# A change to a kernel

A Trainium2 kernel in raw Bass. Each change is traced through the code before it is run; then its result is given, and at the end why.

## The inputs

From the reference program:

~~~python
kernel_name = 'mk_adj_ffn_d4_adj_r2_65ee2d'
~~~

The reference program's inputs, by name, type and shape:

~~~text
x: float32 [16, 512, 128]
adj: float32 [512, 512]
L0_gnn_Wg0: float32 [128, 128]
L0_gnn_bg0: float32 [128]
L0_gnn_Wg1: float32 [128, 128]
L0_gnn_bg1: float32 [128]
L0_gnn_Wih: float32 [4, 512, 128]
L0_gnn_Whh: float32 [4, 512, 128]
L0_gnn_bih: float32 [4, 512]
L0_gnn_bhh: float32 [4, 512]
L0_ffn_Wg: float32 [8, 128]
L0_ffn_bg: float32 [8]
L0_ffn_W1: float32 [8, 512, 128]
L0_ffn_b1: float32 [8, 512]
L0_ffn_W2: float32 [8, 128, 512]
L0_ffn_b2: float32 [8, 128]
L1_gnn_alpha_train: float32 [512]
L1_gnn_w: float32 [128, 128]
L1_gnn_d: float32 [128]
L1_gnn_fc_in_w: float32 [128, 128]
L1_gnn_fc_in_b: float32 [128]
L1_ffn_Wr: float32 [128, 8]
L1_ffn_br: float32 [8]
L1_ffn_W1: float32 [8, 128, 256]
L1_ffn_b1: float32 [8, 256]
L1_ffn_W2: float32 [8, 256, 128]
L1_ffn_b2: float32 [8, 128]
L1_ffn_gamma: float32 [128]
L1_ffn_beta: float32 [128]
L2_gnn_W1: float32 [128, 128]
L2_gnn_b1: float32 [128]
L2_gnn_W2: float32 [128, 128]
L2_gnn_b2: float32 [128]
L2_ffn_Wg: float32 [128, 8]
L2_ffn_bg: float32 [8]
L2_ffn_bias: float32 [8]
L2_ffn_W1: float32 [8, 128, 256]
L2_ffn_b1: float32 [8, 256]
L2_ffn_W2: float32 [8, 256, 128]
L2_ffn_b2: float32 [8, 128]
L3_gnn_W_lin: float32 [128, 128]
L3_gnn_W_val: float32 [128, 128]
L3_gnn_a: float32 [4, 32]
L3_gnn_W_out: float32 [128, 128]
L3_gnn_src: int32 [256]
L3_gnn_dst: int32 [256]
L3_ffn_gamma: float32 [128]
L3_ffn_beta: float32 [128]
L3_ffn_Wr: float32 [128, 8]
L3_ffn_br: float32 [8]
L3_ffn_W1: float32 [8, 128, 256]
L3_ffn_b1: float32 [8, 256]
L3_ffn_W2: float32 [8, 256, 128]
L3_ffn_b2: float32 [8, 128]
~~~

## The kernel

This version passes the check below. Parts that the changes do not touch are left out, as marked.

~~~python
import math
from contextlib import ExitStack
import concourse.bass as bass
import numpy as np
from concourse import mybir
F32 = mybir.dt.float32
BF16 = mybir.dt.bfloat16
ALU = mybir.AluOpType
ACT = mybir.ActivationFunctionType
AX = mybir.AxisListType
P = 128
N = 512
NB = N // P
# ... lines 14 to 26 left out
                def _(sp):
                    for s in self.held:
                        sp.sem_clear(s)
        self.stack.close()
class Count:
    def __init__(self):
        self.n = 0
    def next(self):
        self.n += 1
        return self.n
    def restart(self):
        self.n = 0
def constants(nc, sb, C):
    C.ident = sb("ident", [P, P])
    C.ones = sb("ones", [P, P])
    C.zero = sb("zero", [P, 1])
    C.lneps = sb("lneps", [P, 1])
    with Signals(nc) as signal:
        made = signal("const_made")
        with nc.Block() as block:
            @block.gpsimd
            def _(pool):
                nc.gpsimd.memset(C.ident[:, :], 0.0).then_inc(made, 1)
                nc.gpsimd.memset(C.ones[:, :], 1.0).then_inc(made, 1)
                nc.gpsimd.memset(C.zero[:, :], 0.0).then_inc(made, 1)
                nc.gpsimd.memset(C.lneps[:, :], 1e-5).then_inc(made, 1)
                pool.wait_ge(made, 4)
                nc.gpsimd.affine_select(out=C.ident[:, :], in_=C.ident[:, :], compare_op=ALU.not_equal, fill=1.0,
                                        base=0, pattern=[[-1, P]], channel_multiplier=1).then_inc(made, 1)
def tridiagonalize(nc, C, adj_d, adjT_d, V, G, ER, DR, also, beside):
    PW = 16
    PAIR = 2 * PW
    EDGE = N + 2
    with ExitStack() as ctx:
        def sb(name, shape, dt=F32):
            return ctx.enter_context(nc.sbuf_tensor("h_" + name, shape, dt))
        signal = ctx.enter_context(Signals(nc))
        def sem(name):
            return signal("h_" + name)
# ... lines 66 to 68 left out
        masks = sb("masks", [P, NB, 2, EDGE])
# ... lines 70 to 86 left out
        ja, jb, jc, jd = (sb(k, [P, NB + 1]) for k in ("ja", "jb", "jc", "jd"))
# ... lines 88 to 93 left out
        part = sb("part", [P, 4])
# ... lines 95 to 98 left out
        M = ctx.enter_context(nc.psum_tensor("h_M", [P, NB, N], F32))
# ... lines 100 to 107 left out
        loaded, made, ch, also_in = sem("loaded"), sem("masks_made"), sem("chain"), sem("also_in")
# ... lines 109 to 118 left out
        def split_order(ph, kinds=3):
            L = NB - ph
# ... lines 121 to 138 left out
        with nc.Block() as block:
            @block.sync
            def _(sp):
                sp.dma_start(A[:, :, 0:N], adj_d).then_inc(loaded, 16)
                sp.dma_start(AT[:, :, :], adjT_d).then_inc(loaded, 16)
                for dst, src in also:
                    sp.dma_start(dst, src).then_inc(also_in, 16)
                sp.wait_ge(also_in, 16 * len(also))
            @block.gpsimd
            def _(pool):
# ... lines 149 to 154 left out
                nc.gpsimd.affine_select(out=eye[:, :, :], in_=eye[:, :, :], compare_op=ALU.not_equal, fill=1.0, base=0,
                                        pattern=[[P, NB], [-1, N]], channel_multiplier=1).then_inc(made, 1)
                nc.gpsimd.affine_select(out=masks[:, :, 0, :], in_=masks[:, :, 0, :], compare_op=ALU.not_equal, fill=1.0,
                                        base=-1, pattern=[[P, NB], [-1, EDGE]], channel_multiplier=1).then_inc(made, 1)
                for m, off in ((1, 1),):
                    nc.gpsimd.affine_select(out=masks[:, :, m, :], in_=masks[:, :, m, :], compare_op=ALU.is_ge, fill=1.0,
                                            base=off, pattern=[[-P, NB], [1, EDGE]],
                                            channel_multiplier=-1).then_inc(made, 1)
            @block.scalar
            def _(act):
                act.wait_ge(root_in, 1)
                act.sem_clear(root_in)
                nc.scalar.activation(root[:, :], deg[:, :], ACT.Sqrt).then_inc(root_out, 1)
                act.wait_ge(row_out, 1)
                act.sem_clear(row_out)
                nc.scalar.activation(rowS[:, :], bcast[:, :], ACT.Copy).then_inc(row_sb, 1)
                split_parts(act, 0)
            @block.tensor
            def _(pe):
                pe.wait_ge(diag_in, 1)
                pe.sem_clear(diag_in)
                nc.tensor.matmul(bcast[:, :], C.ones[:, :], diag[:, :, :].rearrange("p b m -> p (b m)"),
                                 start=True, stop=True).then_inc(row_out, 1)
# ... lines 178 to 239 left out
        for ph in range(NB):
# ... lines 241 to 245 left out
            with nc.Block() as block:
                @block.sync
                def _(sp):
                    if ph == 0:
                        side.fetch(sp)
                    else:
                        side.store(sp, ph)
                @block.gpsimd
                def _(pool):
                    if ph > 0:
                        side.pool(pool, ph)
                @block.vector
                def _(dve):
                    V_ = nc.vector
                    dve.sem_clear(ch)
                    two = lambda ap: ap.unsqueeze(2).broadcast_to([P, L, 2])
# ... lines 262 to 632 left out
            def _(pe):
                pe.wait_ge(diag_in, 1)
                pe.sem_clear(diag_in)
                nc.tensor.matmul(bcast[:, :], C.ones[:, :], diag[:, :, :].rearrange("p b m -> p (b m)"), start=True,
                                 stop=True).then_inc(row_out, 1)
def eigenvectors(nc, C, G, ER, DR, V, U, UT, begin, beside):
# ... lines 639 to 643 left out
    HALF = N // 2
# ... lines 645 to 647 left out
    with ExitStack() as zctx:
        def keep(name, shape, dt=F32):
            return zctx.enter_context(nc.sbuf_tensor("e_" + name, shape, dt))
        signal = zctx.enter_context(Signals(nc))
        def sem(name):
            return signal("e_" + name)
        made, ch, root_in, root_out = sem("made"), sem("chain"), sem("root_in"), sem("root_out")
# ... lines 655 to 660 left out
        with ExitStack() as fctx:
            side = begin(fctx)
            def sb(name, shape, dt=F32):
                return fctx.enter_context(nc.sbuf_tensor("e_" + name, shape, dt))
            rad, t2, jrow = sb("rad0", [P, N]), sb("t20", [P, N]), sb("jrow", [P, N])
            stepi = sb("stepi", [P, NB, NS])
            X, u, CNT = sb("X", [P, W]), sb("u", [P, 2, W]), sb("CNT", [P, W])
# ... lines 668 to 670 left out
            XD = [sb("XD%d" % b, [P, CH, 2, W]) for b in range(2)]
# ... lines 672 to 680 left out
            less = XD[0][:, :, :, :].rearrange("p k h w -> p (k h) w")
# ... lines 682 to 760 left out
            with nc.Block() as block:
                @block.sync
                def _(sp):
                    side.fetch(sp)
                @block.vector
                def _(dve):
# ... lines 767 to 775 left out
                    def count_below(rnd):
# ... lines 777 to 781 left out
                        for chunk in range(CHUNKS):
                            m = rnd * CHUNKS + chunk
                            b = m % 2
                            B, S = PB[b], scal[b]
# ... lines 786 to 844 left out
                        V_.scalar_tensor_tensor(u[:, 0, :], u[:, 0, :], 0.0, u[:, 1, :], ALU.is_gt, ALU.subtract).then_inc(ch, 1)
# ... lines 846 to 848 left out
                        V_.tensor_tensor(u[:, 0, :], u[:, 0, :], ends[:, 1, 0, :], ALU.subtract).then_inc(ch, 1)
# ... lines 850 to 862 left out
                    for part in range(N // JS):
                        js = slice(part * JS, (part + 1) * JS)
                        V_.tensor_tensor(less, CNT[:, :].unsqueeze(1).broadcast_to([P, JS, W]),
                                         jrow[:, js].unsqueeze(2).broadcast_to([P, JS, W]), ALU.is_le).then_inc(ch, 1)
                        side.add(dve, CHUNKS * SLOTS + 2 * part)
                        dve.wait_ge(ch, done.next())
                        V_.tensor_reduce(t1[:, js], less, AX.X, ALU.add).then_inc(ch, 1)
                        side.add(dve, CHUNKS * SLOTS + 2 * part + 1)
# ... lines 871 to 873 left out
                    for jb in range(NB):
                        V_.scalar_tensor_tensor(picked, points[:, jb * P:(jb + 1) * P], 1.0, C.ident[:, :], ALU.mult, ALU.mult,
                                                accum_out=q4[:, jb:jb + 1]).then_inc(ch, 1)
# ... lines 877 to 882 left out
                    for rnd in range(1, ROUNDS):
# ... lines 884 to 888 left out
                        V_.tensor_tensor(X3, X3, LO[:, :].unsqueeze(2).broadcast_to([P, NB, NS]), ALU.add).then_inc(ch, 1)
# ... lines 890 to 892 left out
                        V_.tensor_tensor(X3, CNT3, J[:, :].unsqueeze(2).broadcast_to([P, NB, NS]), ALU.is_le).then_inc(ch, 1)
# ... lines 894 to 964 left out
        Z = zctx.enter_context(nc.sbuf_tensor("e_Z", [P, NB, N], F32))
        with ExitStack() as ctx:
            def sb(name, shape, dt=F32):
                return ctx.enter_context(nc.sbuf_tensor("e_" + name, shape, dt))
# ... lines 969 to 973 left out
            EB = EE[:, 1, :]
            g1, g2 = sb("g1", [P, NB, N]), sb("g2", [P, NB, N])
            def s3(name, m=N // LEAF):
                return ctx.enter_context(nc.sbuf_tensor("s_" + name, [P, NB, m], F32))
# ... lines 978 to 981 left out
            side = beside(ctx, Z, g1, g2)
            with nc.Block() as block:
                @block.sync
                def _(sp):
                    side.fetch(sp)
                @block.tensor
                def _(pe):
                    side.tensor(pe)
                @block.scalar
                def _(act):
                    act.wait_ge(root_in, 1)
                    nc.scalar.activation(t1[:, :], t1[:, :], ACT.Sqrt).then_inc(root_out, 1)
                    side.scalar(act)
                    act.wait_ge(root_in, 2)
                    nc.scalar.activation(LO[:, :], LO[:, :], ACT.Sqrt).then_inc(root_out, 1)
                @block.vector
                def _(dve):
                    V_ = nc.vector
                    done = Count()
# ... lines 1001 to 1020 left out
                    V_.tensor_tensor(V[:, :, :], V[:, :, :], G[:, :].unsqueeze(1).broadcast_to([P, NB, N]), ALU.mult).then_inc(ch, 1)
# ... lines 1022 to 1030 left out
                    halves = (slice(0, NB), slice(NB, 2 * NB))
                    held = lambda ap: ap.unsqueeze(2).broadcast_to([P, CH, NB])
                    shift = LAM[:, :].unsqueeze(1).broadcast_to([P, CH, NB])
                    def diagonals(chunk):
# ... lines 1035 to 1037 left out
                        for h, d in zip(halves, (D[:, at:at + CH], back)):
                            V_.tensor_tensor(dn[chunk % 2][:, :, h], held(d), shift, ALU.subtract).then_inc(ch, 1)
# ... lines 1040 to 1042 left out
                    two = lambda ap: ap.rearrange("p (h j) -> p h j", h=2)
                    for n in range(N):
# ... lines 1045 to 1048 left out
                        V_.scalar_tensor_tensor(two(t8[:, :]), two(before), 1e20, EE[:, :, n:n + 1].broadcast_to([P, 2, NB]),
# ... lines 1050 to 1066 left out
                    for jb in range(NB):
                        V_.scalar_tensor_tensor(g1[:, jb, :], D[:, :], LAM[:, jb:jb + 1], fwd[:, jb, :], ALU.subtract,
                                                ALU.subtract).then_inc(ch, 1)
# ... lines 1070 to 1072 left out
                    V_.tensor_tensor(g1[:, :, :], bwd, g1[:, :, :], ALU.subtract).then_inc(ch, 1)
# ... lines 1074 to 1081 left out
                    for jb in range(NB):
                        V_.tensor_scalar(g1[:, jb, :], g1[:, jb, :], q4[:, jb:jb + 1], 1e4, ALU.is_gt, ALU.mult).then_inc(ch, 1)
                        side.tick()
                        dve.wait_ge(ch, done.next())
                        V_.tensor_tensor(g1[:, jb, :], g1[:, jb, :], pos[:, :], ALU.add).then_inc(ch, 1)
# ... lines 1087 to 1094 left out
                    for jb in range(NB):
                        V_.tensor_scalar(t1[:, :], pos[:, :], q4[:, jb:jb + 1], None, ALU.is_equal).then_inc(ch, 1)
# ... lines 1097 to 1101 left out
                        V_.scalar_tensor_tensor(t2[:, 1:N], ES[:, 0:N - 1], -1.0, R[:, N - 2::-1, NB + jb], ALU.mult, ALU.mult).then_inc(ch, 1)
                        side.tick()
                        dve.wait_ge(ch, done.next())
                        V_.tensor_tensor_scan(Z[:, jb, :], t2[:, :], t1[:, :], 0.0, ALU.mult, ALU.add).then_inc(ch, 1)
                        side.tick()
                        dve.wait_ge(ch, done.next())
                        V_.scalar_tensor_tensor(t2[:, :], ES[:, :], -1.0, R[:, :, jb], ALU.mult, ALU.mult).then_inc(ch, 1)
                        side.tick()
                        dve.wait_ge(ch, done.next())
                        V_.tensor_tensor_scan(g2[:, jb, ::-1], t2[:, ::-1], t1[:, ::-1], 0.0, ALU.mult, ALU.add).then_inc(ch, 1)
                        side.tick()
                        dve.wait_ge(ch, done.next())
                        V_.tensor_tensor(Z[:, jb, :], Z[:, jb, :], g2[:, jb, :], ALU.add).then_inc(ch, 1)
                        side.tick()
                        dve.wait_ge(ch, done.next())
                        V_.tensor_tensor(Z[:, jb, :], Z[:, jb, :], t1[:, :], ALU.subtract).then_inc(ch, 1)
                        side.tick()
                        dve.wait_ge(ch, done.next())
                        V_.scalar_tensor_tensor(t1[:, :], Z[:, jb, :], 1.0, Z[:, jb, :], ALU.mult, ALU.mult,
                                                     accum_out=q4[:, jb:jb + 1]).then_inc(ch, 1)
# ... lines 1122 to 1144 left out
                    for jb in range(NB):
                        V_.tensor_scalar(Z[:, jb, :], Z[:, jb, :], q4[:, jb:jb + 1], None, ALU.mult).then_inc(ch, 1)
# ... lines 1147 to 1150 left out
                    V_.tensor_tensor(g1[:, :, :], Z[:, :, :], Z[:, :, :], ALU.mult).then_inc(ch, 1)
# ... lines 1152 to 1167 left out
                    while size < N:
# ... lines 1169 to 1171 left out
                        mb = mass[:, :, 0:2 * m].rearrange("p j (s h) -> p j s h", h=2)[:, :, :, 1]
                        sa = sg[:, :, 0:2 * m].rearrange("p j (s h) -> p j s h", h=2)[:, :, :, 0]
                        sbb = sg[:, :, 0:2 * m].rearrange("p j (s h) -> p j s h", h=2)[:, :, :, 1]
                        z4 = Z[:, :, :].rearrange("p j (s w) -> p j s w", w=2 * size)
                        e3 = ES[:, :].rearrange("p (s w) -> p s w", w=2 * size)
                        for jb in range(NB):
                            V_.tensor_copy(be[:, jb, 0:m], e3[:, :, size - 1]).then_inc(ch, 1)
# ... lines 1179 to 1197 left out
                        V_.tensor_tensor(T(host), ma, mb, ALU.is_ge).then_inc(ch, 1)
                        dve.wait_ge(ch, done.next())
                        V_.tensor_tensor(T(a2), T(va), T(vb), ALU.subtract).then_inc(ch, 1)
# ... lines 1201 to 1207 left out
                        V_.tensor_tensor(T(mh), ma, mb, ALU.max).then_inc(ch, 1)
# ... lines 1209 to 1227 left out
                        V_.tensor_tensor(T(mx), ma, mb, ALU.mult).then_inc(ch, 1)
# ... lines 1229 to 1249 left out
                        V_.tensor_tensor(T(x1), sa, sbb, ALU.subtract).then_inc(ch, 1)
# ... lines 1251 to 1255 left out
                        V_.tensor_tensor(T(x1), T(x1), T(st), ALU.subtract).then_inc(ch, 1)
                        dve.wait_ge(ch, done.next())
                        V_.tensor_tensor(T(x1), T(x1), T(k1), ALU.mult).then_inc(ch, 1)
                        dve.wait_ge(ch, done.next())
                        V_.tensor_tensor(T(st), T(st), T(x1), ALU.add).then_inc(ch, 1)
                        dve.wait_ge(ch, done.next())
                        V_.tensor_tensor(T(mx), ma, mb, ALU.add).then_inc(ch, 1)
                        dve.wait_ge(ch, done.next())
                        V_.tensor_copy(mass[:, :, 0:m], T(mx)).then_inc(ch, 1)
                        dve.wait_ge(ch, done.next())
                        V_.tensor_copy(sg[:, :, 0:m], T(st)).then_inc(ch, 1)
                        dve.wait_ge(ch, done.next())
                        size *= 2
                    for jb in range(NB):
                        V_.tensor_scalar(Z[:, jb, :], Z[:, jb, :], sg[:, jb, 0:1], None, ALU.mult).then_inc(ch, 1)
                        dve.wait_ge(ch, done.next())
                    side.finish()
                    dve.wait_ge(side.added, B)
                    dve.wait_ge(ch, done.n)
                    dve.sem_clear(ch)
        with ExitStack() as ctx:
            def sb(name, shape, dt=F32):
                return ctx.enter_context(nc.sbuf_tensor("q_" + name, shape, dt))
            signal = ctx.enter_context(Signals(nc))
            def sem(name):
# ... lines 1281 to 1388 stand in the diff
def flat(ap):
    return ap.rearrange("p a b -> p (a b)")
def load(nc, C, pairs, name="x"):
    with Signals(nc) as signal:
        done = signal(name + "_weights_in")
        with nc.Block() as block:
            @block.sync
            def _(sp):
                for dst, src in pairs:
                    sp.dma_start(dst, src).then_inc(done, 16)
                sp.wait_ge(done, 16 * len(pairs))
                sp.sem_clear(done)
def statistics(nc, C, signal, src, mean, rstd, name, pairs=()):
    with ExitStack() as ctx:
        st = ctx.enter_context(nc.sbuf_tensor(name + "_ln_st", [P, T, 6], F32))
        a = ctx.enter_context(nc.sbuf_tensor(name + "_ln_a", [P, T], F32))
        b = ctx.enter_context(nc.sbuf_tensor(name + "_ln_b", [P, T], F32))
        v = ctx.enter_context(nc.sbuf_tensor(name + "_ln_v", [P, T], F32))
        sd = ctx.enter_context(nc.sbuf_tensor(name + "_ln_sd", [P, T], F32))
        ch, var_in, sd_out = signal(name + "_ln_chain"), signal(name + "_ln_var"), signal(name + "_ln_sd_out")
        weights_in = signal(name + "_weights_in")
        with nc.Block() as block:
            if pairs:
                @block.sync
                def _(sp):
                    for dst, dram in pairs:
                        sp.dma_start(dst, dram).then_inc(weights_in, 16)
                    sp.wait_ge(weights_in, 16 * len(pairs))
            @block.vector
            def _(dve):
# ... lines 1419 to 1425 left out
                done = Count()
# ... lines 1427 to 1429 left out
                V_.tensor_tensor(b[:, :], me, mo, ALU.subtract).then_inc(ch, 1)
# ... lines 1431 to 1457 left out
            def _(act):
                act.wait_ge(var_in, 1)
                act.sem_clear(var_in)
                nc.scalar.activation(sd[:, :], v[:, :], ACT.Sqrt).then_inc(sd_out, 1)
def normalize(nc, dve, ch, done, dst, X, mean, rstd, tile0, n):
    for k in range(n):
        ins = nc.vector.tensor_scalar(dst[:, k, :], X[:, ds(tile0 + k, 1), :].rearrange("p o d -> p (o d)"),
                                      mean[:, ds(tile0 + k, 1)], rstd[:, ds(tile0 + k, 1)], ALU.subtract, ALU.mult)
    return ins
def top2(nc, dve, ch, done, LG, RI, n, rows, W, want_exp):
    V_ = nc.vector
    m, d, r, w1 = W["m"], W["d"], W["r"], W["w1"]
    o1, o2, l2, cb = W["o1"], W["o2"], W["l2"], W["cb"]
    bc = lambda t: t.unsqueeze(2).broadcast_to([rows, n, E])
    ri = RI[0:rows, :].unsqueeze(1).broadcast_to([rows, n, E])
# ... lines 1473 to 1494 left out
    V_.tensor_tensor(w1, d, m, ALU.subtract).then_inc(ch, 1)
# ... lines 1496 to 1509 left out
class Dense:
# ... lines 1511 to 1513 left out
        self.nc, self.X, self.hs, self.spill = nc, X, hs, spill
        self.slots = B * E * (F // P)
        self.FC = F // P
        def sb(nm, shape, dt=F32):
            return stack.enter_context(nc.sbuf_tensor(f"{name}_{nm}", shape, dt))
        signal = stack.enter_context(Signals(nc))
        def sem(nm):
            return signal(f"{name}_{nm}")
# ... lines 1522 to 1529 left out
    def front(self, C, w, name):
        nc, X, CB, spill = self.nc, self.X, self.CB, self.spill
        with ExitStack() as ctx:
            def sb(nm, shape, dt=F32):
                return ctx.enter_context(nc.sbuf_tensor(f"{name}_{nm}", shape, dt))
            signal = ctx.enter_context(Signals(nc))
            def sem(nm):
                return signal(f"{name}_{nm}")
# ... lines 1538 to 1555 left out
            with nc.Block() as block:
                @block.gpsimd
                def _(pool):
                    nc.gpsimd.memset(B2[:, :, :], 0.0).then_inc(ri_made, 1)
                    nc.gpsimd.iota(RI[:, :], pattern=[[-1, E]], base=E, channel_multiplier=0,
                                   allow_small_or_imprecise_dtypes=True).then_inc(ri_made, 1)
                    pool.wait_ge(ri_made, 2)
# ... lines 1563 to 1566 left out
            with nc.Block() as block:
                @block.sync
                def _(sp):
                    for g in range(B):
                        sp.wait_ge(xt_full, g + 1)
                        sp.dma_start(spill[g], xts[:, g % 4, :]).then_inc(spilled[g % 4], 16)
                    for b in range(4):
                        sp.wait_ge(spilled[b], 16 * B // 4)
                @block.vector
                def _(dve):
                    V_ = nc.vector
                    done = Count()
# ... lines 1579 to 1583 left out
                    V_.tensor_tensor(LG[:, :, :], lp[:, :].rearrange("p (t e) -> p t e", e=E),
                                     br[:, :].unsqueeze(1).broadcast_to([P, T, E]), ALU.add).then_inc(ch, 1)
# ... lines 1586 to 1597 left out
                def _(act):
                    for g in range(B):
# ... lines 1600 to 1603 left out
                        nc.scalar.copy(xts[:, g % 4, :], tp[:, g % 2, :]).then_inc(xt_full, 1)
# ... lines 1605 to 1607 left out
                    nc.scalar.copy(CT[:, :, :], cp[:, :, :]).then_inc(ct_in, 1)
                @block.tensor
                def _(pe):
                    for g in range(B + 1):
                        if g < B:
# ... lines 1613 to 1615 left out
                            for k in range(GT):
                                ins = nc.tensor.transpose(tp[:, g % 2, k * P:(k + 1) * P], XG[:, g % 2, k, :], C.ident[:, :])
# ... lines 1618 to 1626 left out
                    for q in range(T // TB):
                        ins = nc.tensor.transpose(cp[:, q, :], CB[:, q * TB:(q + 1) * TB, :].rearrange("p t e -> p (t e)"), C.ident[:, :])
# ... lines 1629 to 1680 left out
def all_experts(nc, C, signal, X, XT, W1, W2, b1, b2, CB, name, F, func):
    NU, UC = E * F // 256, 2
    GT = 4
    with ExitStack() as bctx:
        def sb(nm, shape, dt=F32):
            return bctx.enter_context(nc.sbuf_tensor(f"{name}_{nm}", shape, dt))
        def sem(nm):
            return signal(f"{name}_{nm}")
# ... lines 1689 to 1698 left out
        with nc.Block() as block:
            @block.tensor
            def _(pe):
                pe.sem_inc(y_free, 2)
                with pe.Fori(0, B) as g:
                    rows_t = XT[:, ds(g, 1), :].rearrange("p o s -> p (o s)")
                    def up(u):
# ... lines 1706 to 1719 left out
                    up(0)
                    for u in range(NU):
                        if u + 1 < NU:
                            up(u + 1)
                        if u == 0:
                            pe.wait_ge(cg_full, 1)
                            pe.sem_inc(cg_full, -1)
                            for k in range(GT):
                                ins = nc.tensor.transpose(cp[:, k * P:(k + 1) * P], CG[:, k * E:(k + 1) * E], C.ident[:, :])
# ... lines 1729 to 1737 left out
            def _(act):
                nc.scalar.activation(CT[:, 0:1], b2[:, 0:1], func).then_inc(warm, 1)
                act.wait_ge(warm, 1)
                with act.Fori(0, B) as g:
                    for u in range(NU):
# ... lines 1743 to 1747 left out
                        if u == 0:
                            act.wait_ge(cp_full, 1)
                            act.sem_inc(cp_full, -1)
                            nc.scalar.copy(CT[:, :], cp[:, :]).then_inc(ct_full, 1)
            @block.vector
            def _(dve):
                V_ = nc.vector
                with dve.Fori(0, B) as g:
                    done = Count()
# ... lines 1757 to 1779 left out
def chosen_experts(nc, C, signal, X, XT, XG, mean, rstd, w, b2, CBT, BS, index, share, YB, name, F, func):
    GT, FC, BUF = 4, F // P, 3
    with ExitStack() as bctx:
        def sb(nm, shape, dt=F32):
            return bctx.enter_context(nc.sbuf_tensor(f"{name}_{nm}", shape, dt))
        def sem(nm):
            return signal(f"{name}_{nm}")
# ... lines 1787 to 1796 left out
        with nc.Block() as block:
            @block.sync
            def _(sp):
                for g in range(B):
                    k = g % BUF
                    if g >= BUF:
                        sp.wait_ge(y_full, 2 * (g - BUF) + 2)
                    for c in range(2):
                        e = sp.value_load(index[0:1, c, g:g + 1], min_val=0, max_val=E - 1)
                        sp.dma_start(S1[:, k, c, :], w["W1"][:, ds(e, 1), :].rearrange("p o f -> p (o f)")).then_inc(weights_in[k], 16)
                        sp.dma_start(S2[:, k, c, :], w["W2"][:, ds(e * FC, FC), :].rearrange("p f d -> p (f d)")).then_inc(weights_in[k], 16)
            @block.tensor
            def _(pe):
                for g in range(B):
                    k, a = g % BUF, g % 2
                    pe.wait_ge(weights_in[k], 64 * (g // BUF + 1))
                    for c in range(2):
                        for f in range(FC):
                            nc.tensor.matmul(hp[:, c, f, :], S1[:, k, c, f * P:(f + 1) * P], XT[:, g, :], start=True,
# ... lines 1816 to 1818 left out
                    nc.tensor.matmul(bp[:, a, 0:D], CBT[:, g:g + 1].broadcast_to([E, P]), b2[:, :], start=True, stop=True).then_inc(bp_full, 1)
# ... lines 1820 to 1855 left out
def experts(nc, C, X, w, name, F, func, by_batch=False, affine=False, post=False):
    GT = 4
    with ExitStack() as ctx:
        def sb(nm, shape, dt=F32):
            return ctx.enter_context(nc.sbuf_tensor(f"{name}_{nm}", shape, dt))
        signal = ctx.enter_context(Signals(nc))
        def sem(nm):
            return signal(f"{name}_{nm}")
# ... lines 1864 to 1872 left out
        XT = sb("XT", [P, B, S])
# ... lines 1874 to 1943 left out
                def _(act):
                    with act.Fori(0, B // 2) as i:
                        for b in range(2):
                            act.wait_ge(tp_full[b], 1)
                            act.sem_inc(tp_full[b], -1)
                            ins = nc.scalar.copy(XT[:, ds(i * 2 + b, 1), :].rearrange("p o s -> p (o s)"), tp[:, b, :])
                            ins.then_inc(xg_free[b], 1)
                            if not by_batch:
                                nc.scalar.copy(xts[:, b, :], tp[:, b, :]).then_inc(xt_full[b], 1)
# ... lines 1953 to 1977 left out
                    def _(pool):
                        nc.gpsimd.iota(RI[:, :], pattern=[[-1, E]], base=E, channel_multiplier=0,
                                       allow_small_or_imprecise_dtypes=True).then_inc(made, 1)
                        if by_batch:
                            nc.gpsimd.memset(bdm[:, :, :], 0.0).then_inc(made, 1)
                            pool.wait_ge(made, 2)
                            nc.gpsimd.affine_select(out=bdm[:, :, :], in_=bdm[:, :, :], compare_op=ALU.not_equal, fill=1.0,
                                                    base=0, pattern=[[-1, B], [0, E]], channel_multiplier=1).then_inc(made, 1)
                    @block.scalar
                    def _(act):
                        for _ in range(2 if by_batch else 0):
                            act.wait_ge(exp_in, 1)
                            act.sem_clear(exp_in)
                            nc.scalar.activation(ex[:, 0, :], ex[:, 0, :], ACT.Exp).then_inc(exp_out, 1)
                        act.wait_ge(exp_in, 1)
                        act.sem_clear(exp_in)
                        nc.scalar.activation(W["d"], W["w1"], ACT.Exp).then_inc(exp_out, 1)
# ... lines 1995 to 2125 left out
class Graph:
# ... lines 2127 to 2130 left out
    def __init__(self, nc, C, stack, banks, X, w, adjT_d, spill, name="g0"):
        self.nc, self.C, self.X, self.w, self.adjT_d, self.spill, self.banks = nc, C, X, w, adjT_d, spill, banks
        def sb(nm, shape, dt=F32):
            return stack.enter_context(nc.sbuf_tensor(f"{name}e_{nm}", shape, dt))
        signal = stack.enter_context(Signals(nc))
        def sem(nm):
            return signal(f"{name}e_{nm}")
        self.AT = sb("AT", [P, NB, N])
        self.W0, self.W1, self.b0, self.b1 = sb("W0", [P, D]), sb("W1", [P, D]), sb("b0", [1, D]), sb("b1", [P, D])
        self.XG, self.G, self.H, self.Y, self.HL = (sb(k, [P, S]) for k in ("XG", "G", "H", "Y", "HL"))
# ... lines 2141 to 2148 left out
        self.done = Count()
# ... lines 2150 to 2152 left out
        at = slot - self.FIRST
# ... lines 2154 to 2158 left out
        i, at = divmod(slot - self.LEAD, self.EACH)
# ... lines 2160 to 2174 left out
        kind, i, at = self.stage(slot)
# ... lines 2176 to 2203 left out
    def pool(self, pool, ph):
# ... lines 2205 to 2207 left out
        for i in range(B):
            if i + 1 < B and self.phase(self.slot_of("ax", i) // 2) == ph:
                self.rows(pool, i + 1)
            if self.phase(self.slot_of("y", i) // 2 + 1) == ph:
                pool.wait_ge(self.y_in, i + 1)
                Y = self.Y[:, :].rearrange("p (n d) -> p n d", d=D)
                self.nc.gpsimd.tensor_tensor(Y, Y, self.b1[:, :].unsqueeze(1).broadcast_to([P, NB, D]), ALU.add).then_inc(self.y1_in, 1)
    def deviations(self, pool):
        G_, ch, done = self.nc.gpsimd, self.pch, self.done
# ... lines 2217 to 2275 left out
        nc, C, AT, bank = self.nc, self.C, self.AT, lambda i: self.banks[i % 2]
        kind, i, at = self.stage(slot)
# ... lines 2278 to 2316 left out
def diffusion_lstm(nc, C, X, w, held, name="g0"):
    with ExitStack() as ctx:
        def sb(nm, shape, dt=F32):
            return ctx.enter_context(nc.sbuf_tensor(f"{name}_{nm}", shape, dt))
        signal = ctx.enter_context(Signals(nc))
        def sem(nm):
            return signal(f"{name}_{nm}")
# ... lines 2324 to 2328 left out
        PG = [ctx.enter_context(nc.psum_tensor(f"{name}_PG{st}", [P, 4, S], F32)) for st in range(2)]
# ... lines 2330 to 2457 left out
class Ode:
    STEPS = 8
    TURN = 29
    def __init__(self, nc, C, stack, X, w, adj_d, U, UT, Z, g1, g2, name="g1"):
        self.nc, self.C, self.X = nc, C, X
        def sb(nm, shape, dt=F32):
            return stack.enter_context(nc.sbuf_tensor(f"{name}_{nm}", shape, dt))
        signal = stack.enter_context(Signals(nc))
        def sem(nm):
            return signal(f"{name}_{nm}")
# ... lines 2468 to 2492 left out
        self.x_full, self.ty_out, self.y_in, self.q_out, self.u_in = (sem(k) for k in ("x_full", "ty_out", "y_in", "q_out", "u_in"))
        self.v_out, self.v_in, self.h_out, self.hs_in, self.added = (sem(k) for k in ("v_out", "v_in", "h_out", "hs_in", "added"))
        self.done = Count()
# ... lines 2496 to 2500 left out
        V_, ch, done, C = self.nc.vector, self.ch, self.done, self.C
# ... lines 2502 to 2553 left out
        V_, ch, done, C, STEPS = self.nc.vector, self.ch, self.done, self.C, self.STEPS
# ... lines 2555 to 2568 left out
        made = {}
# ... lines 2570 to 2603 left out
        for turn in range(-1, B + 1):
# ... lines 2605 to 2635 left out
        for _ in self.work:
            pass
    def scalar(self, act):
# ... lines 2639 to 2643 left out
        for out, made, full in ((self.L1T, self.l1t_out, self.l1t_in), (self.L2T, self.l2t_out, self.l2t_in),
                                (self.L3T, self.l3t_out, self.l3t_in), (self.L3, self.l3_out, self.l3_in),
                                (self.L6T, self.l6t_out, self.l6t_in)):
# ... lines 2647 to 2649 left out
        wide = lambda t: t.rearrange("p (n d) -> p n d", d=D)
# ... lines 2651 to 2667 left out
        nc, C, R, Fr, Gm, Q, TY, PR, XG, YT = self.nc, self.C, self.R, self.Fr, self.Gm, self.Q, self.TY, self.PR, self.XG, self.YT
# ... lines 2669 to 2719 left out
        for turn, g in enumerate(range(-1, B)):
# ... lines 2721 to 2752 left out
def spectral(nc, C, X, w, name="g2"):
    with ExitStack() as ctx:
        def sb(nm, shape, dt=F32):
            return ctx.enter_context(nc.sbuf_tensor(f"{name}_{nm}", shape, dt))
        signal = ctx.enter_context(Signals(nc))
        def sem(nm):
            return signal(f"{name}_{nm}")
        U, UT = C.U, C.UT
# ... lines 2761 to 2844 left out
def attention(nc, C, X, w, adj_d, name="g3"):
    NE, EB, HD, HW = 256, 2, 4, 32
    BH = B * HD
    with ExitStack() as ctx:
        def sb(nm, shape, dt=F32):
            return ctx.enter_context(nc.sbuf_tensor(f"{name}_{nm}", shape, dt))
        signal = ctx.enter_context(Signals(nc))
        def sem(nm):
            return signal(f"{name}_{nm}")
# ... lines 2854 to 2872 left out
        ch, made, pe_ok, ln_ok = sem("ch"), sem("made"), sem("pe_ok"), sem("ln_ok")
# ... lines 2874 to 2876 left out
        VT = sb("VT", [P, EB, B, D])
# ... lines 2878 to 2883 left out
                def _(pool):
                    for t, pat, cm in ((node, [[P, NB]], 1), (pos, [[1, N]], 0), (eid, [[P, EB]], 1)):
                        nc.gpsimd.iota(t[:, :], pattern=pat, base=0, channel_multiplier=cm, allow_small_or_imprecise_dtypes=True).then_inc(made, 1)
# ... lines 2887 to 2938 left out
                def _(act):
                    act.wait_ge(ln_ok, 1)
                    nc.scalar.activation(lna[:, :], a0[:, :], ACT.Ln, bias=tiny[:, 0:1]).then_inc(ln_ok, 1)
                @block.tensor
                def _(pe):
                    pe.wait_ge(pe_ok, 1)
                    for e in range(EB):
                        for r in range(NB):
                            nc.tensor.matmul(PR[:, e, :], OS[:, r, e * P:(e + 1) * P], A[:, r, :], start=(r == 0), stop=(r == NB - 1))
                    for e in range(EB):
                        for f in range(EB):
                            ins = nc.tensor.transpose(PX[:, 0, f * NE + e * P:f * NE + (e + 1) * P], NX[:, 0, e, f * P:(f + 1) * P], C.ident[:, :])
                    ins.then_inc(made, 1)
# ... lines 2952 to 3091 left out
                def _(act):
                    act.wait_ge(less_in, 1)
                    nc.scalar.activation(EE[:, :, :], EE[:, :, :], ACT.Exp).then_inc(exp_out, 1)
# ... lines 3095 to 3138 left out
                def _(act):
                    for g in range(B):
                        act.wait_ge(yt_made, g + 1)
                        if g >= 2:
                            act.wait_ge(po_made, g - 1)
                        nc.scalar.copy(YT[:, g % 2, :], PY[:, g % 2, :]).then_inc(yt_full, 1)
def program(nc, d, out):
# ... lines 3146 to 3148 left out
    with ExitStack() as ctx:
        def sb(name, shape, dt=F32):
            return ctx.enter_context(nc.sbuf_tensor(name, shape, dt))
        constants(nc, sb, C)
        C.U, C.UT = sb("U", [P, NB, N]), sb("UT", [P, NB, N])
        X = sb("X", [P, T, D])
        with ExitStack() as ectx:
            V, G, ER, DR = (ectx.enter_context(nc.sbuf_tensor("t_" + k, s, F32)) for k, s in
# ... lines 3157 to 3176 left out
            def _(sp):
                sp.dma_start(out, X[:, :, :]).then_inc(stored, 16)
                sp.wait_ge(stored, 16)
# ... lines 3180 to 3228 left out
~~~

## The check

Each version is built for the chip and then run in the instruction-level simulator with its race detector on. The run must end, and the outputs must be finite and agree with the reference within bounds. A version can fail by a data race, a semaphore race, a deadlock, NaN or inf, wrong values, a read of memory that it has not written, or a refusal by the build. The simulator fills memory that was never written with NaN and refuses most reads of bytes that still belong to an earlier tile.

## Change 1, to the kernel above

~~~diff
--- before.py
+++ after.py
@@ -1281,108 +1281,154 @@
                 return signal("q_" + name)
             PT = ctx.enter_context(nc.psum_tensor("q_PT", [P, NB, N], F32))
             PG = ctx.enter_context(nc.psum_tensor("q_PG", [P, 4, N], F32))
-            VT, M = sb("VT", [P, N]), sb("M", [P, N])
-            Y = sb("Y", [P, N])
-            pw, pwT, XT = sb("pw", [P, 2, NB, P]), sb("pwT", [P, 2, NB, P]), sb("XT", [P, 2, NB, P])
+            HALF, SQ = NB // 2, 6
+            WIDE = HALF * P
+            M, WT, VT = sb("M", [P, N]), sb("WT", [P, NB, N]), Z
+            PW, X = sb("PW", [P, 2, 2, 2 * WIDE]), sb("X", [P, 2, WIDE])
             up, lw = sb("up", [P, P]), sb("lw", [P, P])
-            pe_done, v_done, made = sem("pe_done"), sem("v_done"), sem("made")
-            SQ = 6
+            masks, gram_out, z_out, u_in, pw_out, pw_in = (sem(k) for k in ("masks", "gram_out", "z_out", "u_in", "pw_out", "pw_in"))
+            x_out, x_in, vt_out, vt_in, wt_out, wt_in = (sem(k) for k in ("x_out", "x_in", "vt_out", "vt_in", "wt_out", "wt_in"))
+            m_out, m_in, d_out, u_less, ut_out = (sem(k) for k in ("m_out", "m_in", "d_out", "u_less", "ut_out"))
+            u_dve = sem("u_dve")
+            wt_dve = sem("wt_dve")
+            powers_in = lambda r, h: 2 * (h + 1) if r == 0 else 4 + 2 * (r - 1) + h + 1
+            two = lambda ap: ap.rearrange("p (n m) -> p n m", n=HALF)
             with nc.Block() as block:
                 @block.gpsimd
                 def _(pool):
                     nc.gpsimd.affine_select(out=up[:, :], in_=C.ones[:, :], compare_op=ALU.is_gt, fill=0.0, base=0,
-                                            pattern=[[1, P]], channel_multiplier=-1).then_inc(made, 1)
+                                            pattern=[[1, P]], channel_multiplier=-1).then_inc(masks, 1)
                     nc.gpsimd.affine_select(out=lw[:, :], in_=C.ones[:, :], compare_op=ALU.is_gt, fill=0.0, base=0,
-                                            pattern=[[-1, P]], channel_multiplier=1).then_inc(made, 1)
+                                            pattern=[[-1, P]], channel_multiplier=1).then_inc(masks, 1)
                 @block.tensor
                 def _(pe):
-                    turn = Count()
-                    for jb in range(NB):
-                        for ib in range(NB):
+                    for h in range(2):
+                        for i in range(HALF):
+                            ks = slice((h * HALF + i) * P, (h * HALF + i + 1) * P)
+                            for ib in range(NB):
+                                ins = nc.tensor.matmul(PG[:, h, i * P:(i + 1) * P], V[:, ib, ks], V[:, ib, ks], start=(ib == 0),
+                                                       stop=(ib == NB - 1))
+                        ins.then_inc(gram_out, 1)
+                    for ib in range(NB):
+                        for jb in range(NB):
                             ins = nc.tensor.transpose(PT[:, ib, jb * P:(jb + 1) * P], Z[:, jb, ib * P:(ib + 1) * P], C.ident[:, :])
-                    ins.then_inc(pe_done, 1)
-                    pe.wait_ge(v_done, turn.next())
-                    for pn in range(NB):
-                        ks = slice(pn * P, (pn + 1) * P)
-                        for ib in range(NB):
-                            ins = nc.tensor.matmul(PG[:, 0, ks], V[:, ib, ks], V[:, ib, ks], start=(ib == 0), stop=(ib == NB - 1))
-                    ins.then_inc(pe_done, 1)
-                    pe.wait_ge(v_done, turn.next())
+                        ins.then_inc(z_out, 1)
                     for r in range(SQ):
                         a, b = r % 2, (r + 1) % 2
-                        for pn in range(NB):
-                            ks = slice(pn * P, (pn + 1) * P)
-                            nc.tensor.matmul(PG[:, 0, ks], pwT[:, a, pn, :], pw[:, a, pn, :], start=True, stop=True)
-                            ins = nc.tensor.matmul(PG[:, 1, ks], pw[:, a, pn, :], pwT[:, a, pn, :], start=True, stop=True)
-                        ins.then_inc(pe_done, 1)
-                        pe.wait_ge(v_done, turn.next())
-                        for pn in range(NB):
-                            ins = nc.tensor.matmul(PG[:, 3, pn * P:(pn + 1) * P], pw[:, b, pn, :], XT[:, a, pn, :], start=True, stop=True)
-                        ins.then_inc(pe_done, 1)
-                        pe.wait_ge(v_done, turn.next())
+                        for h in range(2):
+                            pe.wait_ge(pw_in, powers_in(r, h))
+                            for i in range(HALF):
+                                pw, pwT = PW[:, a, h, i * P:(i + 1) * P], PW[:, a, h, WIDE + i * P:WIDE + (i + 1) * P]
+                                if r < SQ - 1:
+                                    nc.tensor.matmul(PG[:, h, i * P:(i + 1) * P], pwT, pw, start=True, stop=True)
+                                ins = nc.tensor.matmul(PG[:, h, WIDE + i * P:WIDE + (i + 1) * P], pw, pwT, start=True, stop=True)
+                            ins.then_inc(pw_out, 1)
+                        if 1 <= r <= NB:
+                            pn = r - 1
+                            if pn < HALF:
+                                pe.wait_ge(u_in, pn + 1)
+                            else:
+                                pe.wait_ge(u_dve, pn - HALF + 1)
+                            for ib in range(NB):
+                                ins = nc.tensor.transpose(PT[:, pn, ib * P:(ib + 1) * P], V[:, ib, pn * P:(pn + 1) * P], C.ident[:, :])
+                            ins.then_inc(vt_out, 1)
+                        for h in range(2):
+                            pe.wait_ge(pw_in, powers_in(r + 1, h))
+                            pe.wait_ge(x_in, 2 * r + h + 1)
+                            for i in range(HALF):
+                                ins = nc.tensor.matmul(PG[:, 2 + h, i * P:(i + 1) * P], PW[:, b, h, WIDE + i * P:WIDE + (i + 1) * P],
+                                                       X[:, h, i * P:(i + 1) * P], start=True, stop=True)
+                            ins.then_inc(x_out, 1)
+                    pe.wait_ge(vt_in, NB)
+                    pe.wait_ge(x_in, 2 * SQ + 2)
                     for pn in range(NB - 1, -1, -1):
+                        nc.tensor.matmul(PT[:, pn, :], X[:, pn // HALF, (pn % HALF) * P:(pn % HALF + 1) * P], VT[:, pn, :], start=True,
+                                         stop=True).then_inc(wt_out, 1)
+                    for turn, pn in enumerate(range(NB - 1, -1, -1)):
                         ks = slice(pn * P, (pn + 1) * P)
-                        for ib in range(NB):
-                            nc.tensor.transpose(PG[:, 1, ib * P:(ib + 1) * P], V[:, ib, ks], C.ident[:, :])
-                        for ib in range(NB):
-                            ins = nc.tensor.matmul(PG[:, 2, :], V[:, ib, ks], U[:, ib, :], start=(ib == 0), stop=(ib == NB - 1))
-                        ins.then_inc(pe_done, 1)
-                        pe.wait_ge(v_done, turn.next())
-                        nc.tensor.matmul(PG[:, 2, :], XT[:, SQ % 2, pn, :], M[:, :], start=True, stop=True).then_inc(pe_done, 1)
-                        pe.wait_ge(v_done, turn.next())
-                        for ib in range(NB):
-                            ins = nc.tensor.matmul(PT[:, ib, :], VT[:, ib * P:(ib + 1) * P], Y[:, :], start=True, stop=True)
-                        ins.then_inc(pe_done, 1)
-                        pe.wait_ge(v_done, turn.next())
-                    for mb in range(NB):
-                        for ib in range(NB):
-                            ins = nc.tensor.transpose(PT[:, mb, ib * P:(ib + 1) * P], U[:, ib, mb * P:(mb + 1) * P], C.ident[:, :])
-                    ins.then_inc(pe_done, 1)
-                    pe.wait_ge(v_done, turn.next())
+                        for c in range(2):
+                            cs = slice(c * WIDE, (c + 1) * WIDE)
+                            if turn > 0:
+                                pe.wait_ge(u_less, 2 * (turn - 1) + c + 1)
+                            for ib in range(NB):
+                                ins = nc.tensor.matmul(PG[:, c, 0:WIDE], V[:, ib, ks], U[:, ib, cs], start=(ib == 0), stop=(ib == NB - 1))
+                            ins.then_inc(m_out, 1)
+                        if turn == 0:
+                            pe.wait_ge(wt_in, 1)
+                            pe.wait_ge(wt_dve, NB - 1)
+                        for c in range(2):
+                            pe.wait_ge(m_in, 2 * turn + c + 1)
+                            for ib in range(NB):
+                                at = (ib % 2) * WIDE
+                                ins = nc.tensor.matmul(PT[:, 2 * c + ib // 2, at:at + WIDE], WT[:, pn, ib * P:(ib + 1) * P],
+                                                       M[:, c * WIDE:(c + 1) * WIDE], start=True, stop=True)
+                            ins.then_inc(d_out, 1)
+                    for c in range(2):
+                        pe.wait_ge(u_less, 2 * (NB - 1) + c + 1)
+                        for mb in (2 * c, 2 * c + 1):
+                            for ib in range(NB):
+                                ins = nc.tensor.transpose(PG[:, (mb + 2) % NB, ib * P:(ib + 1) * P], U[:, ib, mb * P:(mb + 1) * P],
+                                                          C.ident[:, :])
+                            ins.then_inc(ut_out, 1)
+                @block.scalar
+                def _(act):
+                    for ib in range(HALF):
+                        act.wait_ge(z_out, ib + 1)
+                        nc.scalar.copy(U[:, ib, :], PT[:, ib, :]).then_inc(u_in, 1)
+                    for r in range(SQ):
+                        b = (r + 1) % 2
+                        part = slice(0 if r < SQ - 1 else WIDE, 2 * WIDE)
+                        for h in range(2):
+                            act.wait_ge(pw_out, 2 * r + h + 1)
+                            nc.scalar.copy(PW[:, b, h, part], PG[:, h, part]).then_inc(pw_in, 1)
+                        if 1 <= r <= NB:
+                            act.wait_ge(vt_out, r)
+                            nc.scalar.copy(VT[:, r - 1, :], PT[:, r - 1, :]).then_inc(vt_in, 1)
+                    act.wait_ge(wt_out, 1)
+                    nc.scalar.copy(WT[:, NB - 1, :], PT[:, NB - 1, :]).then_inc(wt_in, 1)
+                    for k in range(2 * NB):
+                        act.wait_ge(m_out, k + 1)
+                        c = k % 2
+                        nc.scalar.copy(M[:, c * WIDE:(c + 1) * WIDE], PG[:, c, 0:WIDE]).then_inc(m_in, 1)
+                    for mb in (0, 2):
+                        act.wait_ge(ut_out, mb + 1)
+                        nc.scalar.copy(UT[:, mb, :], PG[:, (mb + 2) % NB, :]).then_inc(u_in, 1)
+                    act.wait_ge(u_in, HALF + 2)
                 @block.vector
                 def _(dve):
                     V_ = nc.vector
-                    done, t = Count(), Count()
-                    mids = Count()
-                    mids.n = 2
-                    dve.wait_ge(made, 2)
-                    dve.wait_ge(pe_done, t.next())
-                    V_.tensor_copy(U[:, :, :], PT[:, :, :]).then_inc(v_done, 1)
-                    dve.wait_ge(v_done, done.next())
-                    gram = PG[:, 0, :].rearrange("p (n m) -> p n m", n=NB)
-                    wide = lambda m: m[:, :].unsqueeze(1).broadcast_to([P, NB, P])
-                    dve.wait_ge(pe_done, t.next())
-                    V_.tensor_tensor(pw[:, 0], gram, wide(up), ALU.mult).then_inc(made, 1)
-                    mids.next()
-                    V_.tensor_tensor(pwT[:, 0], gram, wide(lw), ALU.mult).then_inc(made, 1)
-                    dve.wait_ge(made, mids.next())
-                    V_.tensor_tensor(XT[:, 0], wide(C.ident), pwT[:, 0], ALU.subtract).then_inc(v_done, 1)
-                    dve.wait_ge(v_done, done.next())
+                    wide = lambda m: m[:, :].unsqueeze(1).broadcast_to([P, HALF, P])
+                    dve.wait_ge(masks, 2)
+                    for h in range(2):
+                        gram = two(PG[:, h, 0:WIDE])
+                        dve.wait_ge(gram_out, h + 1)
+                        V_.tensor_tensor(two(PW[:, 0, h, 0:WIDE]), gram, wide(up), ALU.mult).then_inc(pw_in, 1)
+                        V_.tensor_tensor(two(PW[:, 0, h, WIDE:2 * WIDE]), gram, wide(lw), ALU.mult).then_inc(pw_in, 1)
+                        dve.wait_ge(pw_in, 2 * h + 1)
+                        V_.tensor_tensor(two(X[:, h, :]), wide(C.ident), two(PW[:, 0, h, 0:WIDE]), ALU.subtract).then_inc(x_in, 1)
+                    for ib in range(HALF, NB):
+                        dve.wait_ge(z_out, ib + 1)
+                        V_.tensor_copy(U[:, ib, :], PT[:, ib, :]).then_inc(u_dve, 1)
                     for r in range(SQ):
-                        a, b = r % 2, (r + 1) % 2
-                        dve.wait_ge(pe_done, t.next())
-                        V_.tensor_copy(pw[:, b], gram).then_inc(made, 1)
-                        dve.wait_ge(made, mids.next())
-                        V_.tensor_copy(pwT[:, b], PG[:, 1, :].rearrange("p (n m) -> p n m", n=NB)).then_inc(v_done, 1)
-                        done.next()
-                        dve.wait_ge(pe_done, t.next())
-                        V_.tensor_tensor(XT[:, b], XT[:, a], PG[:, 3, :].rearrange("p (n m) -> p n m", n=NB), ALU.add).then_inc(v_done, 1)
-                        dve.wait_ge(v_done, done.next())
-                    for pn in range(NB - 1, -1, -1):
-                        dve.wait_ge(pe_done, t.next())
-                        V_.tensor_copy(VT[:, :], PG[:, 1, :]).then_inc(made, 1)
-                        dve.wait_ge(made, mids.next())
-                        V_.tensor_copy(M[:, :], PG[:, 2, :]).then_inc(v_done, 1)
-                        dve.wait_ge(v_done, done.next())
-                        dve.wait_ge(pe_done, t.next())
-                        V_.tensor_copy(Y[:, :], PG[:, 2, :]).then_inc(v_done, 1)
-                        dve.wait_ge(v_done, done.next())
-                        dve.wait_ge(pe_done, t.next())
-                        V_.tensor_tensor(U[:, :, :], U[:, :, :], PT[:, :, :], ALU.subtract).then_inc(v_done, 1)
-                        dve.wait_ge(v_done, done.next())
-                    dve.wait_ge(pe_done, t.next())
-                    V_.tensor_copy(UT[:, :, :], PT[:, :, :]).then_inc(v_done, 1)
-                    dve.wait_ge(v_done, done.next())
+                        for h in range(2):
+                            dve.wait_ge(x_out, 2 * r + h + 1)
+                            dve.wait_ge(x_in, 2 * r + h + 1)
+                            V_.tensor_tensor(X[:, h, :], X[:, h, :], PG[:, 2 + h, 0:WIDE], ALU.add).then_inc(x_in, 1)
+                    for k, pn in enumerate(range(NB - 2, -1, -1)):
+                        dve.wait_ge(wt_out, k + 2)
+                        V_.tensor_copy(WT[:, pn, :], PT[:, pn, :]).then_inc(wt_dve, 1)
+                    for k in range(2 * NB):
+                        c = k % 2
+                        u = U[:, :, c * WIDE:(c + 1) * WIDE]
+                        dve.wait_ge(d_out, k + 1)
+                        if k >= 2:
+                            dve.wait_ge(u_less, k - 1)
+                        less = PT[:, 2 * c:2 * c + 2, :].rearrange("p a (b n) -> p (a b) n", b=2)
+                        V_.tensor_tensor(u, u, less, ALU.subtract).then_inc(u_less, 1)
+                    for mb in (1, 3):
+                        dve.wait_ge(ut_out, mb + 1)
+                        V_.tensor_copy(UT[:, mb, :], PG[:, (mb + 2) % NB, :]).then_inc(u_dve, 1)
+                    dve.wait_ge(u_dve, HALF + 2)
 B, S, D, T = 16, 512, 128, 64
 E = 8
 EPS = 1e-5
~~~

### Trace

1. Hunk by hunk.
   - Allocation: VT, Y, pw, pwT and XT go. WT `[P,NB,N]`, PW `[P,2,2,512]` and X `[P,2,256]` come, and VT becomes an alias of Z. HALF=2, WIDE=256, SQ=6.
   - Semaphores: `pe_done`, `v_done` and `made` give way to about nineteen named ones.
   - Pool: the two masks now raise `masks`.
   - Tensor: grams go into PG banks 0 and 1, Z transposes into PT 0..3, powers into PG[h], x products into PG[2+h]. V transposes, WT products and updates go into PT, and the final transposes into PG[(mb+2)%4].
   - Scalar: a new stream copies U, PW, VT, WT, M and UT.
   - Vector: masks, X, half of U, three WT blocks, the U subtraction and half of UT.

2. Space. The old temporaries VT, M, Y take 6 KiB and pw, pwT, XT 12 KiB. The new M takes 2, WT 8, PW 8 and X 2 KiB. That is 20 against 18 KiB, small growth. PSUM has PT with four banks and PG with four, as before.

3. Operand legality. Every SBUF tensor is F32, each matmul output is at most 512 fp32 inside one bank, and no DVE instruction takes two PSUM inputs. Pool touches only SBUF. Nothing is refused here.

4. Arithmetic. The old code built `XT = I - lw` and used XT^T as the middle factor. The new one builds `X = I - up` and adds `pw @ X` by using pwT as lhsT. WT = X^T VT, so WT^T M = V X M, the same product. At r=5 only the pwT half is computed and copied (`part` starts at WIDE), and the last x product reads only that half. The values are right if the order holds.

5. Is Z dead when VT overwrites it? ACT writes VT[:,0,:] after `vt_out` 1, a later PE instruction than all sixteen Z transposes. The Trainium skill's TensorE page says matmuls complete in program order, so the reads are over.

6. PT reuse. The V transpose for pn=0 at r=1 waits `u_in` 1, pn=1 waits 2, and pn=2,3 wait `u_dve` 1,2. Those are the copies out of the same banks. WT products wait `vt_in` 4. Updates at turn 0 wait `wt_in` 1 and `wt_dve` 3, so all four WT copies have left PT. Later turns wait both `u_less` counts of the previous turn before the M products, so DVE has finished reading PT.

7. The M chain. `m_out` counts 1..8, and ACT copies in that order. PE waits `m_in` 2*turn+c+1, also 1..8. Overwriting M at turn 1 follows `m_out` 3, a PE completion after turn 0's updates. The DVE subtract waits `d_out` k+1. This closes with one incrementing engine per semaphore.

8. Tail. PE waits `u_less` 7, then 8. Transposes of mb 0,1 go into PG 2,3, whose last DVE read was closed by `x_in` 14. Those of mb 2,3 go into PG 0,1, closed by `m_in`. `ut_out` reaches 4: ACT waits 1 and 3, DVE 2 and 4. With mb=0 on bank 2 and mb=1 on bank 3, the banks stay separate between engines. The final waits `u_in` 4 and `u_dve` 4 match 2+2 each.

9. X chain. DVE raises `x_in` to 1,2 and then by 12 to 14. PE waits 2r+h+1: 1 and 2 at r=0, 11 and 12 at r=5. `x_out` is raised by PE alone. In-place X follows the product that reads it. No deadlock appears.

10. Now `pw_in`, which has two incrementing engines. DVE runs `.then_inc(pw_in, 1)` twice for each h, four in all. ACT runs `nc.scalar.copy(PW[:, b, h, part], PG[:, h, part]).then_inc(pw_in, 1)` per r and h. PE waits `powers_in(0,0)=2`, `powers_in(0,1)=4`, `powers_in(1,0)=5`, `powers_in(1,1)=6`. Are all four DVE increments ordered before ACT's first?

11. By hand: DVE finishes up and lw for h=0, so pw_in=2. PE passes its wait for 2, issues the r=0 h=0 products and raises `pw_out` to 1. ACT, past its two U copies, waits only `act.wait_ge(pw_out, 1)`, copies PG bank 0 and raises pw_in. Nothing in that path depends on DVE's h=1 multiplies: PE waited for 2, ACT for `z_out` and `pw_out`. DVE may still be on its h=0 `X` subtraction. So pw_in can be 3 with no h=1 work done.

12. Consequences. `dve.wait_ge(pw_in, 2 * h + 1)` at h=1 waits for 3, meant as the h=1 `up` product, and ACT's increment can meet it instead. The following X instruction reads PW[:,0,1,0:256], and the Trainium skill's VectorE page says the DRAIN does not make a same-engine read-after-write safe. Likewise `pe.wait_ge(pw_in, 4)` can be met by two DVE increments for h=0, one from ACT and the `up` of h=1, while the `lw` product is unfinished. PE would then read PW[:,0,1,256:512] and write PG bank 1 while DVE reads it.

13. Does any earlier wait save this? PE's `u_dve` and `x_in` waits come after the r=0 power loop. ACT waits on no DVE semaphore before its first pw_in increment. In a typical timing DVE may finish during PE's sixteen Z transposes, but duration is not an order. The other two-engine pairs are split (`u_in`/`u_dve`, `wt_in`/`wt_dve`), and `pw_in` is not.

14. Later rounds: after all four DVE increments only ACT raises pw_in, in its order, so 7..16 are sound. The fault sits in the first round.

15. Weighing: arithmetic, space, bank reuse and remaining counts close. The remaining fault is the `pw_in` count, which increments from two unordered engines can meet at values 3 and 4. The data race behind it exists only through that ambiguous wait, so a semaphore race is the expected first report. A pass would need a detector satisfied by the likely timing.

Verdict before the run: it fails with a semaphore race (chance of passing: 14 in 100).

### Result

The version failed with a semaphore race.

~~~text
SemaphoreRace: Activation (I-77459) increments semaphore 244:q_pw_in from 4 to 5 and is not ordered after DVE (I-77525)'s wait for it >= 3, which can be met by DVE (I-77522) (incremented it to 3) and also by this update: on hardware the wait may pass after either.
~~~

## Trying a fix

Steps 10 to 12 found it. Activation's 4-to-5 increment of q_pw_in is its first copy into PW; DVE's wait for 3 is `dve.wait_ge(pw_in, 2 * h + 1)` at h=1. The repair counts the mask products apart from ACT's copies, for DVE and PE alike.

~~~diff
--- before.py
+++ after.py
@@ -1292,5 +1292,5 @@
             u_dve = sem("u_dve")
             wt_dve = sem("wt_dve")
-            powers_in = lambda r, h: 2 * (h + 1) if r == 0 else 4 + 2 * (r - 1) + h + 1
+            powers_in = lambda r, h: 2 * (r - 1) + h + 1
             two = lambda ap: ap.rearrange("p (n m) -> p n m", n=HALF)
             with nc.Block() as block:
@@ -1317,5 +1317,8 @@
                         a, b = r % 2, (r + 1) % 2
                         for h in range(2):
-                            pe.wait_ge(pw_in, powers_in(r, h))
+                            if r == 0:
+                                pe.wait_ge(masks, 2 * h + 4)
+                            else:
+                                pe.wait_ge(pw_in, powers_in(r, h))
                             for i in range(HALF):
                                 pw, pwT = PW[:, a, h, i * P:(i + 1) * P], PW[:, a, h, WIDE + i * P:WIDE + (i + 1) * P]
@@ -1403,7 +1406,7 @@
                         gram = two(PG[:, h, 0:WIDE])
                         dve.wait_ge(gram_out, h + 1)
-                        V_.tensor_tensor(two(PW[:, 0, h, 0:WIDE]), gram, wide(up), ALU.mult).then_inc(pw_in, 1)
-                        V_.tensor_tensor(two(PW[:, 0, h, WIDE:2 * WIDE]), gram, wide(lw), ALU.mult).then_inc(pw_in, 1)
-                        dve.wait_ge(pw_in, 2 * h + 1)
+                        V_.tensor_tensor(two(PW[:, 0, h, 0:WIDE]), gram, wide(up), ALU.mult).then_inc(masks, 1)
+                        V_.tensor_tensor(two(PW[:, 0, h, WIDE:2 * WIDE]), gram, wide(lw), ALU.mult).then_inc(masks, 1)
+                        dve.wait_ge(masks, 2 * h + 3)
                         V_.tensor_tensor(two(X[:, h, :]), wide(C.ident), two(PW[:, 0, h, 0:WIDE]), ALU.subtract).then_inc(x_in, 1)
                     for ib in range(HALF, NB):
~~~

`masks` goes to 2 by Pool, then to 6 by DVE, which first waits for 2, so its increments are ordered after Pool's. PE waits for 4 and 6, DVE for 3 and 5. ACT alone raises `pw_in`, from 1 to 12, matching the shortened `powers_in`. No semaphore is added. The remaining risk is a second fault hidden behind the first report, in a bank reuse or a left-out line; the printed waits close, so a pass is likely. Chance of passing: 88 in 100.

The patched version passed the check.

The pass confirms the first-round diagnosis; the patched version was not run on a chip. The patch cures the fault: `masks` has two incrementing engines, but DVE raises it only after its own wait for Pool's two increments, so no unordered increment can meet the waits for 3 to 6. It gives up no overlap and no part of the change. No other printed semaphore needs the same mending.

## Why change 1 failed

The deciding rule behind the message: an increment that a wait for at least a count did not count, and that could meet it in place of a counted one, must be ordered after that wait, or after the increments it counted. ACT's first copy was ordered after neither.

Before the change no ACT stream ran here. PE alone raised `pe_done`, DVE alone raised `v_done`, and `made` took DVE's increments only after `dve.wait_ge(made, 2)`.

A chip could be harmed through PE's early read of the `lw` product. DVE's own early read is less certain: the Trainium skill's VectorE page also reports that one intervening DVE op removed the stale read. Neither harm was shown on a chip.

The trace in hindsight. The forecast before the run was right, by the true cause; steps 10 to 12 decided it. Step 12 leaves out that the `lw` multiply stands between the `up` product and the X instruction, and the VectorE page reports that one intervening DVE op removed the stale read; its case against PE's wait for 4 does not need that rule. Step 15 stops short where it says the count "can meet at values 3 and 4": PE's wait for 5 is ambiguous too. With three DVE increments PE can pass 4 after ACT's first, and ACT's second then makes 5 while `lw` is unfinished. The space, 20 against 18 KiB, and the `x_in` total of 14 recount correctly. The result settles step 13's doubt: the checker asks for an order, and likely timing did not satisfy it. The early read and the bank overlap of step 12 were not reported; the patched version orders both through `masks`.

To carry over. When a pipelined rewrite lets two engines increment one semaphore, check for each counted wait whether the second engine can contribute before the first engine's intended increments are done. A trigger that needs only part of the first engine's work, as PE's wait for 2 did, can leave later counts ambiguous.
